# A change to a kernel

A Trainium2 kernel in Tile for eight cores. Each change is traced through the code before it is run; then its result is given, and at the end why.

## The inputs

From the reference program:

~~~python
kernel_name = 'mk_seq_postln_d1_jaxref_r2_4bfdb3'
_drawn_inputs = setup_float32
def setup_float32(seed: int=0):
    np.random.seed(seed)
    _w = jnp.asarray
    def _L0_attn_setup():
        import jax, jax.numpy as jnp
        import numpy as np
        NUM_HEADS = 16
        HIDDEN = 512
        HEAD = HIDDEN // NUM_HEADS
        key = jax.random.key(0)
        k1, k2 = jax.random.split(key)
        embeddings = jax.random.normal(k1, (4, 1024, HIDDEN), dtype=jnp.float32)
        w_qkv = jax.random.normal(k2, (HIDDEN, 3 * HIDDEN), dtype=jnp.float32) * (1.0 / np.sqrt(HIDDEN))
        return {'embeddings': embeddings, 'w_qkv': w_qkv}
    _L0_attn_in = _L0_attn_setup()
    def _L0_ffn_setup():
        import jax, jax.numpy as jnp
        import numpy as np
        BLOCK = 16
        _GRID = jnp.array([0.0, 0.5, 1.0, 1.5, 2.0, 3.0, 4.0, 6.0], dtype=jnp.float32)
        _MID = jnp.array([0.25, 0.75, 1.25, 1.75, 2.5, 3.5, 5.0], dtype=jnp.float32)
        def fp4_quant_dequant(x):
            shape = x.shape
            xb = x.reshape(shape[:-1] + (shape[-1] // BLOCK, BLOCK))
            scale = jnp.max(jnp.abs(xb), axis=-1, keepdims=True) / 6.0
            scale = jnp.maximum(scale, jnp.float32(1e-12))
            xn = xb / scale
            idx = jnp.searchsorted(_MID, jnp.abs(xn))
            q = _GRID[idx] * jnp.sign(xn) * scale
            return q.reshape(shape)
        def fp4_linear(x, w):
            xq = fp4_quant_dequant(x)
            wq = fp4_quant_dequant(w)
            return jnp.einsum('bsk,nk->bsn', xq, wq)
        key = jax.random.key(0)
        k1, k2, k3, k4 = jax.random.split(key, 4)
        H, I = (512, 1408)
        x = jax.random.normal(k1, (4, 2048, H), dtype=jnp.float32)
        w_gate = jax.random.normal(k2, (I, H), dtype=jnp.float32) * 0.02
        w_up = jax.random.normal(k3, (I, H), dtype=jnp.float32) * 0.02
        w_down = jax.random.normal(k4, (H, I), dtype=jnp.float32) * 0.02
        return {'x': x, 'w_gate': w_gate, 'w_up': w_up, 'w_down': w_down}
    _L0_ffn_in = _L0_ffn_setup()
    _d = {'L0_attn_embeddings': _L0_attn_in['embeddings'], 'L0_attn_w_qkv': _L0_attn_in['w_qkv'], 'L0_ffn_w_gate': _L0_ffn_in['w_gate'], 'L0_ffn_w_up': _L0_ffn_in['w_up'], 'L0_ffn_w_down': _L0_ffn_in['w_down']}
    _x0 = _d['L0_attn_embeddings']
    _d['L0_attn_embeddings'] = jax.random.normal(jax.random.fold_in(jax.random.key(0), 1), (8, 1024, 512), dtype=_x0.dtype)
    del _x0
    return _d
def setup_float32(seed=0):
    import zlib
    import numpy as np
    out = dict(_drawn_inputs(seed))
    spreads = {}
    factors = {}
    for name, (base, spread) in spreads.items():
        noise = np.random.default_rng([zlib.crc32(name.encode()), seed]).standard_normal(out[name].shape)
        drawn = base * np.exp(spread * noise) if base else spread * noise
        out[name] = jnp.asarray(drawn.astype(out[name].dtype))
    for name, factor in factors.items():
        out[name] = (out[name] * factor).astype(out[name].dtype)
    return out
def setup_inputs():
    return {k: jnp.asarray(v).astype(jnp.bfloat16) for k, v in setup_float32(0).items()}
~~~

## The kernel

This version passes the check below.

~~~python
import numpy as np
import concourse.tile as tile
from concourse import mybir, masks
BF = mybir.dt.bfloat16
F32 = mybir.dt.float32
I32 = mybir.dt.int32
I16 = mybir.dt.int16
ALU = mybir.AluOpType
ACTF = mybir.ActivationFunctionType
AX = mybir.AxisListType
S, H, NH, D, I = 1024, 512, 16, 32, 1408
NT, KT = S // 128, H // 128
NB_I, NB_H = I // 16, H // 16
R = 8
IS, DS = I // R, H // R
GU = KT * IS
SH = 2 * GU + 11 * DS
CH = (8, 3)
CB = (0, 8)
KSPLIT = ((0, 4, 8, 12, 16), (0, 8, 16))
MAGIC32 = 1.5 * 2.0**22
ATT_SCALE = 1.0 / np.sqrt(np.float32(H)).item()
def input_shard_spec():
    ax = ("core_a", "core_b", "hbm")
    return {
        "L0_attn_embeddings": (ax, None, None),
        "L0_ffn_w_gate": (ax, None),
        "L0_ffn_w_up": (ax, None),
        "L0_ffn_w_down": (ax, None),
    }
def kernel(tc: tile.TileContext, ins: dict, outs: list) -> None:
    nc = tc.nc
    x_d = ins["L0_attn_embeddings"]
    wqkv_d = ins["L0_attn_w_qkv"]
    wg_d, wu_d, wd_d = ins["L0_ffn_w_gate"], ins["L0_ffn_w_up"], ins["L0_ffn_w_down"]
    out_d = outs[0]
    V, A, PE, G = nc.vector, nc.scalar, nc.tensor, nc.gpsimd
    from contextlib import ExitStack
    with ExitStack() as es:
        const = es.enter_context(tc.sbuf_pool(name="const", bufs=1))
        wtmp = es.enter_context(tc.sbuf_pool(name="wtmp", bufs=1))
        ov = es.enter_context(tc.sbuf_pool(name="ov", bufs=1))
        pp = es.enter_context(tc.sbuf_pool(name="pp", bufs=8))
        work = es.enter_context(tc.sbuf_pool(name="work", bufs=2))
        stat = es.enter_context(tc.sbuf_pool(name="stat", bufs=4))
        ps_sc = es.enter_context(tc.psum_pool(name="ps_sc", bufs=2))
        ps_av = es.enter_context(tc.psum_pool(name="ps_av", bufs=1))
        ps_gu = es.enter_context(tc.psum_pool(name="ps_gu", bufs=1))
        ps_m = es.enter_context(tc.psum_pool(name="ps_m", bufs=1))
        ident = const.tile([128, 128], BF, name="ident")
        masks.make_identity(nc, ident[:])
        x_sb = const.tile([128, NT, H], BF, name="x_sb")
        wqkv = const.tile([128, KT, 3 * H], BF, name="wqkv")
        xT = const.tile([128, KT, S], BF, name="xT")
        qT = const.tile([128, 2, 4, S], BF, name="qT")
        qmask = const.tile([128, 2], F32, name="qmask")
        kT = const.tile([128, 4, S], BF, name="kT")
        v_sb = const.tile([128, NT, NH, D + 1], BF, name="v_sb")
        w_mine = const.tile([128, SH], BF, name="w_mine")
        w_gu = const.tile([128, R, 2 * GU], BF, name="w_gu")
        w_dn = const.tile([128, R, 11 * DS], BF, name="w_dn")
        w_raw = wtmp.tile([88, 4, H], BF, name="w_raw")
        wd_raw = wtmp.tile([64, I], BF, name="wd_raw")
        wq_v = wqkv_d[:, :].rearrange("(t p) c -> p t c", p=128)
        xv = x_d[0, :, :].rearrange("(t p) c -> p t c", p=128)
        def load_w(part):
            nc.sync.dma_start(out=wqkv[:, :, part * H:(part + 1) * H], in_=wq_v[:, :, part * H:(part + 1) * H])
        def load_x(t):
            nc.sync.dma_start(out=x_sb[:, t:t + 2, :], in_=xv[:, t:t + 2, :])
        load_x(0)
        load_x(2)
        load_w(1)
        load_x(4)
        load_x(6)
        load_w(0)
        load_w(2)
        nc.sync.dma_start(out=w_raw[:, 0:2, :], in_=wg_d[:, :].rearrange("(a p) c -> p a c", p=88))
        nc.sync.dma_start(out=w_raw[:, 2:4, :], in_=wu_d[:, :].rearrange("(a p) c -> p a c", p=88))
        nc.sync.dma_start(out=wd_raw[:], in_=wd_d[:, :])
        V.memset(v_sb[:, :, :, D:D + 1], 1.0)
        mhalf = const.tile([128, 1], F32, name="mhalf")
        V.memset(mhalf[:], -0.5)
        V.memset(qmask[:], 0.0)
        for w in range(2):
            for a in range(2):
                r0 = 64 * a + 32 * w
                V.memset(qmask[r0:r0 + 32, w:w + 1], 1.0)
        def bc(ap, n):
            return ap.unsqueeze(2).broadcast_to([ap.shape[0], ap.shape[1], n])
        def x_transpose(t):
            pool, tag = ((ps_m, "m"), (ps_gu, "gu0"), (ps_gu, "gu1"), (ps_av, "av"))[t % 4]
            pt = pool.tile([128, KT, 128], BF, name="xtp", tag=tag)
            for k in range(KT):
                PE.transpose(pt[:, k, :], x_sb[:, t, k * 128:(k + 1) * 128], ident[:])
            dst = xT[:, :, t * 128:(t + 1) * 128]
            if t % 2:
                A.copy(dst, pt[:])
            else:
                V.tensor_copy(dst, pt[:])
        gu_n = [0]
        open_units = {}
        def gu_tag():
            gu_n[0] += 1
            tag = "gu%d" % (gu_n[0] % 2)
            if tag in open_units:
                open_units.pop(tag)()
            return tag
        def qk_proj(part, hq, th):
            ps = ps_gu.tile([128, 512], F32, name="qkp", tag=gu_tag())
            c0 = part * H + hq * 128
            ts = slice(th * 512, (th + 1) * 512)
            for k in range(KT):
                PE.matmul(ps[:], lhsT=wqkv[:, k, c0:c0 + 128], rhs=xT[:, k, ts],
                          start=(k == 0), stop=(k == KT - 1))
            if part == 1:
                A.copy(kT[:, hq, ts], ps[:])
            else:
                A.mul(qT[:, 0, hq, ts], ps[:], qmask[:, 0:1])
                A.mul(qT[:, 1, hq, ts], ps[:], qmask[:, 1:2])
        def v_proj(t):
            ps = ps_gu.tile([128, 512], F32, name="vp", tag=gu_tag())
            for k in range(KT):
                PE.matmul(ps[:], lhsT=xT[:, k, t * 128:(t + 1) * 128], rhs=wqkv[:, k, 2 * H:3 * H],
                          start=(k == 0), stop=(k == KT - 1))
            V.tensor_copy(v_sb[:, t, :, 0:D], ps[:].rearrange("p (h d) -> p h d", d=D))
        def quant_weights(raw, P, nb, half, tag, bufs):
            am = wtmp.tile([P, nb], F32, name="w_am", tag="w_am" + tag, bufs=bufs)
            sc = wtmp.tile([P, nb], F32, name="w_sc", tag="w_sc" + tag, bufs=bufs)
            inv = wtmp.tile([P, nb], F32, name="w_inv", tag="w_inv" + tag, bufs=bufs)
            off = {"d": (0, 5632), "g": (11264, 15360)}[tag]
            t = ov.tile([P, nb, 16], F32, name="w_t", tag="w_t" + tag, bufs=bufs, offset=off[0])
            a = ov.tile([P, nb, 16], F32, name="w_a", tag="w_a" + tag, bufs=bufs, offset=off[1])
            r3 = raw.rearrange("p (b k) -> p b k", k=16)
            V.tensor_reduce(out=am[:], in_=r3, op=ALU.max, axis=AX.X, apply_absolute_value=True)
            V.tensor_scalar(sc[:], am[:], 1.0 / 6.0, 1e-12, op0=ALU.mult, op1=ALU.max)
            V.reciprocal(inv[:], sc[:])
            V.tensor_scalar(inv[:], inv[:], 1.0 - 2.0**-22, None, op0=ALU.mult)
            if half:
                V.tensor_scalar(sc[:], sc[:], 0.5, None, op0=ALU.mult)
            yield
            V.tensor_tensor(out=t[:], in0=r3, in1=bc(inv[:], 16), op=ALU.mult)
            V.tensor_scalar(a[:].bitcast(I32), t[:].bitcast(I32), 0x7F800000, None, op0=ALU.bitwise_and)
            V.tensor_scalar(a[:], a[:], 1.0, MAGIC32, op0=ALU.max, op1=ALU.mult)
            V.tensor_tensor(out=t[:], in0=t[:], in1=a[:], op=ALU.add)
            G.tensor_tensor(out=t[:], in0=t[:], in1=a[:], op=ALU.subtract)
            return t, sc
        def gather(dst, src):
            with tc.collective(replica_groups=[list(range(8))], shared_outs=[dst[:]], sems=1) as cc:
                (recv,) = cc.sems
                inc = cc.remote_dma_broadcast_einops(dst[:], src, remote_sem=recv, repeat="R p f -> S p R f")
                cc.wait_inc(recv, inc, acquire=[dst[:]])
        def weights():
            pend = []
            def gu_out(m, wq):
                ps = ps_m.tile([128, KT, IS], BF, name="wtp", tag="m")
                for k in range(KT):
                    for a in range(2):
                        PE.transpose(ps[:, k, a * 88:(a + 1) * 88],
                                     wq[:, a, 4 * k:4 * (k + 1), :].rearrange("p k b -> p (k b)"), ident[0:88, 0:88])
                dst = w_mine[:, m * GU:(m + 1) * GU].rearrange("p (t f) -> p t f", t=KT)
                src = ps[:].rearrange("p t (b k) -> p t b k", k=16)
                for c in range(2):
                    n = CH[c]
                    A.copy(dst[:, :, 16 * CB[c]:16 * (CB[c] + n)].rearrange("p t (k b) -> p t b k", b=n),
                           src[:, :, CB[c]:CB[c] + n, :])
            wqs = [wtmp.tile([88, 2, 16, NB_H], BF, name="wgu_q", tag="wgu_q%d" % m) for m in range(2)]
            for j in range(4):
                m, a = j // 2, j % 2
                t, sc = yield from quant_weights(w_raw[:, j, :], 88, NB_H, False, "g", 2)
                G.tensor_tensor(out=wqs[m][:, a, :, :].rearrange("p k b -> p b k"), in0=t[:], in1=bc(sc[:], 16), op=ALU.mult)
                yield
            wq = wtmp.tile([64, I], BF, name="wd_q")
            t, sc = yield from quant_weights(wd_raw[:], 64, NB_I, True, "d", 1)
            gu_out(0, wqs[0])
            t4 = t[:].rearrange("p (r b) k -> p r b k", r=R)
            s4 = sc[:].rearrange("p (r b) -> p r b", r=R)
            yield
            gu_out(1, wqs[1])
            gather(w_gu, w_mine[:, 0:2 * GU])
            yield
            yield
            for c in range(2):
                n = CH[c]
                o = wq[:, 128 * CB[c]:128 * (CB[c] + n)].rearrange("p (k r b) -> p r b k", r=R, b=n)
                for b in range(n):
                    V.tensor_tensor(out=o[:, :, b, :], in0=t4[:, :, CB[c] + b, :],
                                    in1=bc(s4[:, :, CB[c] + b], 16), op=ALU.mult)
            yield
            yield
            ps = ps_m.tile([128, 11, DS], BF, name="wdp", tag="m")
            for j in range(11):
                PE.transpose(ps[:, j, :], wq[:, j * 128:(j + 1) * 128], ident[0:64, 0:64])
            A.copy(w_mine[:, 2 * GU:].rearrange("p (j n) -> p j n", n=DS), ps[:])
            gather(w_dn, w_mine[:, 2 * GU:])
        def scores(t, hp, half):
            hq, w = hp // 2, hp % 2
            sc = ps_sc.tile([128, 2, 512], F32, name="sc", tag="sc")
            for j in range(4):
                kt = half * 4 + j
                for a in range(2):
                    PE.matmul(sc[:, a, j * 128:(j + 1) * 128], lhsT=kT[64 * a:64 * a + 64, hq, kt * 128:(kt + 1) * 128],
                              rhs=qT[64 * a:64 * a + 64, w, hq, t * 128:(t + 1) * 128], start=True, stop=True)
            p = pp.tile([128, 2, 512], BF, name="p", tag="p")
            A.activation(p[:], sc[:], ACTF.Exp, scale=ATT_SCALE)
            return p
        def attn_av(t, hp, ps_pair, av, y):
            for a in range(2):
                h = (hp // 2) * 4 + (hp % 2) + 2 * a
                hl = h % 8
                for kt in range(NT):
                    PE.matmul(av[:, hl, :], lhsT=ps_pair[kt // 4][:, a, (kt % 4) * 128:(kt % 4 + 1) * 128],
                              rhs=v_sb[:, kt, h, :], start=(kt == 0), stop=(kt == NT - 1))
            if hp % 4 == 3:
                g = hp // 4
                rd = stat.tile([128, 8], F32, name="rd", tag="rd")
                cx = work.tile([128, 8, D], BF, name="cx", tag="cx")
                V.reciprocal(rd[:], av[:, :, D])
                V.tensor_tensor(out=cx[:], in0=av[:, :, 0:D], in1=bc(rd[:], D), op=ALU.mult)
                (V if t == NT - 1 else G).tensor_tensor(out=y[:, g * 256:(g + 1) * 256], in0=cx[:].rearrange("p h d -> p (h d)"),
                                in1=x_sb[:, t, g * 256:(g + 1) * 256], op=ALU.add)
        def ln_stats(y, n, last):
            st = stat.tile([128, 6], F32, name="st", tag="st" + n)
            mv = stat.tile([128, 2], F32, name="mv", tag="mv" + n)
            r = stat.tile([128, 1], F32, name="r", tag="r" + n)
            V.bn_stats(st[:], y)
            V.bn_aggr(mv[:], st[:])
            G.tensor_scalar(r[:], mv[:, 1:2], 1e-5, None, op0=ALU.add)
            G.tensor_tensor(out=r[:], in0=r[:], in1=mhalf[:], op=ALU.pow)
            return mv, r
        def ln_apply(y, outp, mv, r):
            V.tensor_scalar(outp, y, mv[:, 0:1], r[:], op0=ALU.subtract, op1=ALU.mult)
        def quant_act(src_kb, nb, mul, tag, fast, sub_eng):
            m1 = work.tile([128, nb], F32, name="m1", tag="m1" + tag)
            V.tensor_reduce(out=m1[:], in_=src_kb.rearrange("p k b -> p b k"), op=ALU.max, axis=AX.X, apply_absolute_value=True)
            sf = work.tile([128, nb], F32, name="sf", tag="sf" + tag)
            ivb = work.tile([128, nb], BF, name="ivb", tag="ivb" + tag)
            scb = work.tile([128, nb], BF, name="scb", tag="scb" + tag)
            V.tensor_scalar(sf[:], m1[:], 1.0 / 6.0, 1e-12 * mul, op0=ALU.mult, op1=ALU.max)
            with nc.allow_low_precision(reason="scale rounded to bf16 as the data it multiplies"):
                V.reciprocal(ivb[:], sf[:])
            G.tensor_copy(scb[:], sf[:])
            yield
            t = work.tile([128, 16, nb], BF, name="qt", tag="qt" + tag)
            e = work.tile([128, 16, nb], BF, name="qe", tag="qe" + tag)
            kb = lambda ap: ap.unsqueeze(1).broadcast_to([128, 16, nb])
            V.tensor_tensor(out=t[:], in0=src_kb, in1=kb(ivb[:]), op=ALU.mult)
            V.tensor_scalar(e[:].bitcast(I16), t[:].bitcast(I16), 0x7F80, None, op0=ALU.bitwise_and)
            V.tensor_scalar(e[:], e[:], 1.0, 96.0, op0=ALU.max, op1=ALU.mult)
            V.tensor_tensor(out=t[:], in0=t[:], in1=e[:], op=ALU.add)
            (V if fast() else sub_eng).tensor_tensor(out=t[:], in0=t[:], in1=e[:], op=ALU.subtract)
            q = work.tile([128, 16, nb], BF, name="qq", tag="qq" + tag)
            (V if fast() else G).tensor_tensor(out=q[:], in0=t[:], in1=kb(scb[:]), op=ALU.mult)
            return q[:].rearrange("p k b -> p (k b)")
        def ffn(t, y):
            last = t == NT - 1
            def fast():
                return last or state["drain"]
            early = 0 if t < 5 else 14
            T_XT, T_U = (11, 13) if t < 6 else (7, 8)
            def to(step):
                while now[0] < step and not fast():
                    now[0] += 1
                    yield
                now[0] = max(now[0], step)
            now = [0]
            yield from to(1)
            x1 = work.tile([128, H], BF, name="x1", tag="x1", bufs=3)
            mv, r = ln_stats(y[:], "a", last)
            yield from to(3)
            ln_apply(y[:], x1[:], mv, r)
            xq = yield from quant_act(x1[:].rearrange("p (b k) -> p k b", k=16), NB_H, 1.0, "x", fast, G)
            now[0] += 1
            yield from to(T_XT)
            pt = ps_gu.tile([128, KT, 128], BF, name="xqp", tag=gu_tag())
            xqT = work.tile([128, KT, 128], BF, name="xqT", tag="xqT")
            for k in range(KT):
                PE.transpose(pt[:, k, :], xq[:, k * 128:(k + 1) * 128], ident[:])
            V.tensor_copy(xqT[:], pt[:])
            yield from to(T_U)
            hT = work.tile([128, 11, 128], BF, name="hT", tag="hT")
            hcs = [work.tile([128, 16, R * n], BF, name="h", tag="h%d" % n) for n in CH]
            hqs = {}
            def finish(u):
                c, k0, k1, ps, N = u
                th = work.tile([128, 256], BF, name="th", tag="th")
                sg = work.tile([128, 256], BF, name="sg", tag="sg")
                A.activation(th[:, 0:N], ps[:, 0, 0:N], ACTF.Tanh, scale=0.5)
                return th, sg
            def finish2(u, th, sg):
                c, k0, k1, ps, N = u
                V.scalar_tensor_tensor(out=sg[:, 0:N], in0=th[:, 0:N], scalar=1.0, in1=ps[:, 0, 0:N], op0=ALU.add, op1=ALU.mult)
                V.tensor_tensor(out=hcs[c][:, k0:k1, :].rearrange("p k b -> p (k b)"), in0=sg[:, 0:N],
                                in1=ps[:, 1, 0:N], op=ALU.mult)
            def closer(tag, u, th, sg):
                done = []
                def close():
                    if not done:
                        done.append(1)
                        if open_units.get(tag) is close:
                            del open_units[tag]
                        finish2(u, th, sg)
                open_units[tag] = close
                return close
            def quant_h(c):
                hqs[c] = yield from quant_act(hcs[c][:], R * CH[c], 2.0, "h%d" % c, fast, V)
            def transpose_h(c):
                n = CH[c]
                pt2 = ps_gu.tile([128, 8, 128], BF, name="hp", tag=gu_tag())
                for j in range(n):
                    PE.transpose(pt2[:, j, :], hqs[c][:, j * 128:(j + 1) * 128], ident[:])
                A.copy(hT[:, CB[c]:CB[c] + n, :], pt2[:, 0:n, :])
            fin = side = None
            for c in range(2):
                n = CH[c]
                nb = R * n
                for k0, k1 in zip(KSPLIT[c], KSPLIT[c][1:]):
                    N = (k1 - k0) * nb
                    tag = gu_tag()
                    ps = ps_gu.tile([128, 2, 256], F32, name="gu", tag=tag)
                    for m in range(2):
                        if fin:
                            fin[1]()
                            if fin[0][0] == 0 and c == 1:
                                side = quant_h(0)
                                next(side)
                            fin = None
                        elif side:
                            next(side, None)
                            side = None
                        for k in range(KT):
                            off = m * GU + k * IS + 16 * CB[c] + k0 * n
                            PE.matmul(ps[:, m, 0:N].rearrange("p (k r b) -> p k r b", k=k1 - k0, r=R), lhsT=xqT[:, k, :],
                                      rhs=w_gu[:, :, off:off + (k1 - k0) * n].rearrange("p r (k b) -> p k r b", b=n),
                                      start=(k == 0), stop=(k == KT - 1))
                        if m == 0 and not state["drain"]:
                            yield
                            now[0] += 1
                    u = (c, k0, k1, ps, N)
                    fin = (u, closer(tag, u, *finish(u)))
                    yield
                    now[0] += 1
            fin[1]()
            if side:
                next(side, None)
            yield from quant_h(1)
            now[0] += 1
            yield from to(26)
            transpose_h(0)
            yield from to(29)
            transpose_h(1)
            yield from to(41 - early)
            pd = ps_m.tile([128, R, DS], F32, name="pd", tag="m")
            for j in range(11):
                if j in (3, 6, 9):
                    yield from to(now[0] + 1)
                PE.matmul(pd[:], lhsT=hT[:, j, :], rhs=w_dn[:, :, j * DS:(j + 1) * DS],
                          start=(j == 0), stop=(j == 10))
            yield from to(45 - early)
            z = work.tile([128, H], BF, name="z", tag="z")
            V.tensor_tensor(out=z[:], in0=pd[:].rearrange("p r n -> p (r n)"), in1=x1[:], op=ALU.add)
            o = work.tile([128, H], BF, name="o", tag="o")
            mv, r = ln_stats(z[:], "b", last)
            yield from to(47 - early)
            ln_apply(z[:], o[:], mv, r)
            every = ov.tile([128, R, H], BF, name="every", tag="every", bufs=2, offset=0)
            gather(every, o[:])
            nc.sync.dma_start(out=out_d[:, t * 128:(t + 1) * 128, :].rearrange("r p c -> p r c"), in_=every[:])
        E = mybir.EngineType
        es.enter_context(tc.manual_schedule(engines={E.PE, E.Activation, E.DVE}))
        for t in range(4):
            x_transpose(t)
        qk_proj(1, 0, 0)
        for t in range(4, 8):
            x_transpose(t)
        qk_proj(0, 0, 0)
        qk_proj(1, 0, 1)
        gens = [weights()]
        state = {"drain": False}
        pending = []
        jobs = []
        for qd in range(1, 4):
            jobs += [(qk_proj, 1, qd, 0), (qk_proj, 1, qd, 1), (qk_proj, 0, qd, 0)]
        vj = [(v_proj, t) for t in range(NT)]
        jobs = jobs[0:3] + vj[0:5] + vj[5:8] + jobs[3:6] + jobs[6:9] + [(qk_proj, 0, qd, 1) for qd in range(4)]
        def flush(lag):
            while len(pending) > lag:
                t, hp, pair = pending.pop(0)
                if hp == 0:
                    state["y"] = work.tile([128, H], BF, name="y", tag="y")
                if hp % 4 == 0:
                    state["av"] = ps_av.tile([128, 8, D + 1], F32, name="av", tag="av")
                attn_av(t, hp, pair, state["av"], state["y"])
                if hp == 7:
                    gens.append(ffn(t, state["y"]))
        def filler(s, ab):
            def job():
                if jobs:
                    j = jobs.pop(0)
                    j[0](*j[1:])
            job()
            if ab:
                flush(3 if s < 6 else 2 if s == 6 else 1)
            for g in list(gens):
                if next(g, "end") == "end":
                    gens.remove(g)
            job()
        for s in range(8 * NT):
            t, hp = s // 8, s % 8
            pair = []
            for half in range(2):
                pair.append(scores(t, hp, half))
                filler(s, half) if half == 0 else None
            pending.append((t, hp, pair))
            filler(s, 1)
        flush(0)
        state["drain"] = True
        while gens:
            for g in list(gens):
                if next(g, "end") == "end":
                    gens.remove(g)
~~~

## The check

Each version is built for the chip and then run in the instruction-level simulator with its race detector on. The run must end, and the outputs must be finite and agree with the reference within bounds. A version can fail by a data race, a semaphore race, a deadlock, NaN or inf, wrong values, a read of memory that it has not written, or a refusal by the build. The simulator fills memory that was never written with NaN and refuses most reads of bytes that still belong to an earlier tile. Tile gives a tile its slot at its first write; tiles of one tag take their slots in the order in which the code first writes them, while other ready work may be reordered; a deadlock over slots is found when the kernel is built.

## Change 1, to the kernel above

~~~diff
--- before.py
+++ after.py
@@ -255,8 +255,8 @@
             last = t == NT - 1
             def fast():
                 return last or state["drain"]
-            early = 0 if t < 5 else 14
-            T_XT, T_U = (11, 13) if t < 6 else (7, 8)
+            T_XT, T_U, T_H0, T_H1, T_PD = ((15, 18, 31, 34, 46) if t < 4 else (13, 16, 29, 32, 38) if t == 4 else (11, 14, 27, 29, 30) if t == 5
+                                           else (7, 10, 17, 18, 19))
             def to(step):
                 while now[0] < step and not fast():
                     now[0] += 1
@@ -302,7 +302,7 @@
                 open_units[tag] = close
                 return close
             def quant_h(c):
-                hqs[c] = yield from quant_act(hcs[c][:], R * CH[c], 2.0, "h%d" % c, fast, V)
+                hqs[c] = yield from quant_act(hcs[c][:], R * CH[c], 2.0, "h%d" % c, fast, G)
             def transpose_h(c):
                 n = CH[c]
                 pt2 = ps_gu.tile([128, 8, 128], BF, name="hp", tag=gu_tag())
@@ -332,7 +332,7 @@
                             PE.matmul(ps[:, m, 0:N].rearrange("p (k r b) -> p k r b", k=k1 - k0, r=R), lhsT=xqT[:, k, :],
                                       rhs=w_gu[:, :, off:off + (k1 - k0) * n].rearrange("p r (k b) -> p k r b", b=n),
                                       start=(k == 0), stop=(k == KT - 1))
-                        if m == 0 and not state["drain"]:
+                        if m == 0 and t < 6 and not state["drain"]:
                             yield
                             now[0] += 1
                     u = (c, k0, k1, ps, N)
@@ -344,23 +344,23 @@
                 next(side, None)
             yield from quant_h(1)
             now[0] += 1
-            yield from to(26)
+            yield from to(T_H0)
             transpose_h(0)
-            yield from to(29)
+            yield from to(T_H1)
             transpose_h(1)
-            yield from to(41 - early)
+            yield from to(T_PD)
             pd = ps_m.tile([128, R, DS], F32, name="pd", tag="m")
             for j in range(11):
                 if j in (3, 6, 9):
                     yield from to(now[0] + 1)
                 PE.matmul(pd[:], lhsT=hT[:, j, :], rhs=w_dn[:, :, j * DS:(j + 1) * DS],
                           start=(j == 0), stop=(j == 10))
-            yield from to(45 - early)
+            yield from to(T_PD + 4)
             z = work.tile([128, H], BF, name="z", tag="z")
             V.tensor_tensor(out=z[:], in0=pd[:].rearrange("p r n -> p (r n)"), in1=x1[:], op=ALU.add)
             o = work.tile([128, H], BF, name="o", tag="o")
             mv, r = ln_stats(z[:], "b", last)
-            yield from to(47 - early)
+            yield from to(T_PD + 6)
             ln_apply(z[:], o[:], mv, r)
             every = ov.tile([128, R, H], BF, name="every", tag="every", bufs=2, offset=0)
             gather(every, o[:])
@@ -415,6 +415,6 @@
         flush(0)
         state["drain"] = True
         while gens:
-            for g in list(gens):
+            for g in gens[::-1]:
                 if next(g, "end") == "end":
                     gens.remove(g)
~~~

### Trace

1. The hunks in order.
 - `early` and the pair `T_XT, T_U` become five step numbers chosen by `t`. They set when the PSUM tags `gu0`/`gu1` and `m` and the `work` tags are taken.
 - `quant_h` passes `G` for the subtract on tiles `qt`, `qe` of tags `h0`, `h1`.
 - The yield between m=0 and m=1 of a gate/up unit now needs `t < 6`.
 - The `to(...)` calls for `transpose_h`, `pd`, `z` and the final `ln_apply` use the new names.
 - The drain loop walks `gens[::-1]`, youngest first.

2. Names first: `early` was read only in `to(41 - early)`, `to(45 - early)` and `to(47 - early)`, and all three lines are replaced. Every branch of the conditional supplies five numbers, so nothing is left unbound.

3. Next comes the clock. A yield in `to` adds 1 to `now`, and each bare yield is followed by `now[0] += 1`. The yield inside `quant_act` for x1 is counted after it returns. So code after `to(n)` runs in call n+1, unless `now` is already past n. The older line `filler(s, half) if half == 0` plus `filler(s, 1)` give two calls per s. `flush(1)` pops (t,7) at s = 8t+8, second filler. So ffn(t) gets call 1 at G_t and G_{t+1} = G_t+16. Older generators run first in a filler. Jobs number 3+8+3+3+4 = 21, two per filler, so they end near s = 5, before any ffn.

4. Calls per tile.
 - t<4: xqp in 16; units start in 19, 21, 23, 25, 27, 29, each m=1 one call later; 31 closes and quantizes; h0 in 32; h1 in 35; pd in 47; z in 51; apply in 53.
 - t=4: xqp 14; units 17..28; h0 30; h1 33; pd 39; z 43; apply 45.
 - t=5: xqp 12; units 15..26; h0 28; h1 30; pd 31; z 32, in the drain.
 - t=6: xqp 8; one unit per call in 11..16; h0, h1 and pd 18, in the drain.

5. Suspicion: does a later tile take the one `m` slot while an earlier `pd` still has matmuls or its read to come? PE and DVE are kept in program order by `manual_schedule`, so with matmuls still to come that would be a cycle, and with only the read to come it could be one. For t<4, pd runs from 47 to the read in 51, and for t<3 the next pd comes 16 later. ffn3's z in call 51 is ffn4's call 35, and pd(4) is call 39. ffn4's z in call 43 is ffn5's call 27, and pd(5) is call 31. The `wtp` and `wdp` tiles of `weights()` come around its first 20 calls, and G_0 is already filler 18 with pd(0) at G_0+46. No overlap in the main loop.

6. Suspicion: can x1 with `bufs=3` be overrun by the later z? x1(t+3) is first written in its call 4, which is ffn(t)'s call 52. z(t), its last reader, is in call 51 for t = 0..3. The margin is one call, but z precedes the new write in DVE order. For t=3 the writer is ffn6, call 4, also ffn3's call 52. x1(7) takes the slot of x1(4), last read in ffn4's call 43. This holds.

7. Does a `gu` tag get retaken between m=0 and m=1 of a unit, when `open_units` does not yet list it?
 - t<4: the neighbour's calls 32 and 35 fall on the younger's 16 and 19. In both, the older one runs first and the younger has no half-written unit.
 - ffn3 against ffn4: ffn3's call 30 (m=1 of unit 6) meets ffn4's xqp in call 14. ffn3 goes first and registers unit 6 on X, so xqp gets Y, whose unit 5 closed in call 29. ffn3's h1 in call 35 meets ffn4's call 19: unit 1 is open on Y, h1 takes X, then unit 2 gets Y and `open_units.pop(tag)()` emits `finish2` first.
 - ffn4 against ffn5: call 28 meets xqp in 12, call 33 meets 17; the same shape.
 - ffn5 against ffn6: ffn6's xqp in call 8 is ffn5's call 24, after m=1 of unit 5; unit 6 in call 25 pops unit 5. ffn5's h0 in 28 and h1 in 30 are ffn6's 12 and 14, where ffn6 has whole units only.
 No half-written unit loses its tag.

8. The dropped mid yield for t≥6: within one call, m=0 runs `fin[1]()` and at c=1 starts `side`; m=1 then takes `elif side: next(side, None)`. `quant_act` has one yield, so the second `next` finishes it and sets `hqs[0]`. The reads in `transpose_h(0)` come in later calls. Complete.

9. Drain, with the reversed walk. G_6 is s = 56, second filler; up to s = 63 that is 15 calls. So ffn6 has ended call 15 (unit 5), ffn5 call 31 and ffn4 is gone. ffn5 is stopped at j = 3 with `pd` half accumulated in slot `m`. Does a younger one claim `m` first?
 - Round 1: ffn7 runs to the yield in `quant_act`. ffn6 does unit 6 and yields. ffn5 does j = 3..10 with no yield, as `fast()` is true, then z and its gather, and ends.
 - Round 2: ffn7 takes xqp on Y, then unit 1 on X, which pops ffn6's unit 6 through `finish2`. ffn6's own `fin[1]()` finds `done` set; `quant_h(1)` reads `hcs[1]` after that write and yields.
 - Round 3: ffn7's unit 2 on Y closes unit 1. ffn6's h0 takes X, its h1 takes Y after popping ffn7's unit 2, and then `pd(6)` begins.
 pd(5) had its last read in round 1, so the order that looked most dangerous is sound.

10. Rotation of the remaining tags. hT is written in 32 and read until 50; hT(t+2) comes at 64, and hT(6) in call 18 is ffn4's call 50, with pd(4) done in 42. `qq` for h0 is written in 28 and read in 32. th and sg: one open unit per tag, with the older closed before the next `finish`, so two buffers suffice. `every` with two buffers comes in t order, gather(5), (6), (7), the same on every core.

11. `G` for the subtract: `t` and `e` are bf16 tiles in SBUF, and `G` already did this for tag `x` and the following multiply. The rule that matters is that GpSimd cannot touch PSUM; no operand is there. Consecutive Pool instructions do not fence the Q7 cores from each other (the Trainium skill, GPSIMD Engine Reference), but subtract and multiply are elementwise on the same partitions, and Tile places the waits. Values are rounded to bf16 as before.

12. Weighing: no place was found where a first write precedes the last access of the slot's earlier tile in program order. The riskiest new access is x1(t+3) one call after z(t), closed by `yield from to(T_PD + 4)` with 46+4 below 48+3. Next is the reversed drain, closed by ffn5 finishing `pd` in round 1. The forecast is a pass.

Verdict before the run: it passes the check (chance of passing: 86 in 100).

### Result

The version passed the check.

## Why change 1 passed

A near version deadlocked:

~~~text
concourse.bass_interp.DeadlockException: Deadlock detected!
Tile pd_4233 (needed by I-4234, InstMatmult from kernel.py::356) is waiting for a slot of tag 'm' of pool 'ps_m' (bufs=1); all of that tag's slots are held by pd_4229.
If the tiles on a line above must be live at the same time, raise bufs= for their tag or give some of them another tag.
Core 0, ins I-4235, InstMatmult from kernel.py::356 deadlocked waiting for instruction I-4234, InstMatmult from kernel.py::356 to start in instruction I-4235
Core 0, ins I-4236, InstMatmult from kernel.py::356 deadlocked waiting for instruction I-4235, InstMatmult from kernel.py::356 to start in instruction I-4236
[cut]
~~~

From that version to this one:

~~~diff
--- before.py
+++ after.py
@@ -256,5 +256,5 @@
             def fast():
                 return last or state["drain"]
-            T_XT, T_U, T_H0, T_H1, T_PD = ((15, 18, 31, 34, 46) if t < 5 else (11, 14, 27, 29, 30) if t == 5
+            T_XT, T_U, T_H0, T_H1, T_PD = ((15, 18, 31, 34, 46) if t < 4 else (13, 16, 29, 32, 38) if t == 4 else (11, 14, 27, 29, 30) if t == 5
                                            else (7, 10, 17, 18, 19))
             def to(step):
~~~

The easiest place to break is the one slot of tag `m` in `ps_m`, where `pd` lives across yields: three matmuls, then stops at j = 3, 6 and 9, then the read into `z`. PE issues in the order written, since `manual_schedule` lists it. If a younger tile writes its `pd` before an older one has issued all eleven matmuls, the younger waits for a slot whose release lies behind it on PE.

The line that prevents this is `(13, 16, 29, 32, 38) if t == 4`. ffn5 starts 16 calls after ffn4. pd(4) begins in ffn4's call 39 and is read in call 43, which is ffn5's call 27; pd(5) begins in call 31.

The near version gave t = 4 the value 46, so pd(4) began in call 47, the same filler as ffn5's call 31. The older generator wrote j = 0 to 2 and yielded; then ffn5 wrote its own first matmul. The message fits: `pd_4229` holds the slot, the three numbers 4230 to 4232 leave room for three matmuls, and `pd_4233` waits at I-4234. It does not print t, but by the count tiles 4 and 5 are the only neighbours whose `pd` calls meet in that version. The one slot and its holder come from the message, and that a tile takes its slot at its first write is stated under the check; Tile releases a tile's slot only after all of its accesses.

On a chip. No chip run of this version is shown, and a pass in the simulator leaves that open.

The trace in hindsight. Step 5 decided it: "ffn4's z in call 43 is ffn5's call 27", with pd(5) in call 31, leaves four calls. The near version loses exactly that margin. Step 9 closed the other `m` risk, since ffn5, left at j = 3, finishes `pd` in the drain's first round, before ffn6 reaches its own. Step 12 ranked `x1` as riskiest, but `m` was already closed. The pass settles the doubts on `gu` tags, `x1` and the reversed drain. No step rested on left-out lines.

To carry over. When step numbers of staggered generators change, count for each neighbouring pair, the pair across two table branches first, when the older one's last access to a single-slot PSUM tag falls against the younger's first write.
